# A change to a kernel

A Trainium2 kernel in raw Bass. Each change is traced through the code before it is run; then its result is given, and at the end why.

## The kernel

This version passes the check below. Parts that the changes do not touch are left out, as marked.

~~~python
# ... lines 1 to 4 stand in the diff
F32 = mybir.dt.float32
F32R = mybir.dt.float32r
BF16 = mybir.dt.bfloat16
F16 = mybir.dt.float16
I32 = mybir.dt.int32
ALU = mybir.AluOpType
ACT = mybir.ActivationFunctionType
N = 1250
NT = 10
R = N // NT
E = 20000
D = 512
KT = D // 128
EPS = 1e-5
BLOCKS, HEADS = 4, 4
DH = D // HEADS
QSCALE = float(DH) ** -0.5
# ... lines 22 to 31 left out
NFREQ = 32
NOISE = 16
TWO_PI = 2.0 * np.pi
PI_A = 6.28125
PI_B = float(np.float32(np.float16(TWO_PI - PI_A)))
PI_C = float(np.float32(TWO_PI - PI_A - PI_B))
PI_MAX = 3.1415925
CHUNKS = [(0, 512), (512, 512), (1024, N - 1024)]
def broadcast_rows(row_ap, rows):
    return bass.AP(row_ap.tensor, row_ap.offset, [[0, rows]] + [list(p) for p in row_ap.ap])
def identity(pool, zeroed, done, t):
    pool.memset(t, 0.0).then_inc(zeroed, 1)
# ... lines 44 to 50 stand in the diff
            return ctx.enter_context(nc.sbuf_tensor(name, shape, dt))
        def sem(name):
            return ctx.enter_context(nc.semaphore(name))
# ... lines 54 to 60 stand in the diff
        weight = sb("weight", [R, ET], F32)
        now = sb("group_pair", [R, 3, 2 * GT], F32)
        packed = scratch[:, 0:2 * HALF].bitcast(I32).rearrange("p (b c) -> p b c", b=2)
        parts = scratch[:, 2 * HALF:4 * HALF].bitcast(I32).rearrange("p (b c) -> p b c", b=2)
        ps = ctx.enter_context(nc.psum_tensor("count_ps", [128, 4, 2, 512], F32))
        edges_in, ids_in, counts_zero = sem("edges_in"), sem("ids_in"), sem("counts_zero")
        prep, group_copied, onehots_ready = sem("prep"), sem("group_copied"), sem("onehots_ready")
        ps_filled, ps_drained = sem("ps_filled"), sem("ps_drained")
# ... lines 69 to 71 left out
        with nc.Block() as block:
            @block.sync
            def _(sp):
                sp.dma_start(raw[:, 0, :], src.rearrange("(p t) -> p t", t=ET)).then_inc(edges_in, 16)
                sp.dma_start(raw[:, 1, :], dst.rearrange("(p t) -> p t", t=ET)).then_inc(edges_in, 16)
            @block.gpsimd
            def _(pool):
                pool.iota(ids[:, :], pattern=[[1, N]], base=0, channel_multiplier=0,
                          allow_small_or_imprecise_dtypes=True).then_inc(ids_in, 1)
                pool.sem_inc(ps_drained, 1)
                pool.sem_inc(parts_added, 1)
                for i in range(NT):
                    pool.memset(counts[:, i, :], 0.0).then_inc(counts_zero, 1)
# ... lines 85 to 130 left out
            def _(pe):
                with pe.Fori(0, GROUPS // 2) as p:
                    for half in range(2):
                        pe.wait_ge(onehots_ready, 2 * p + (half + 1))
                        for m in range(NT):
                            k = half * NT + m
                            pe.wait_ge(ps_drained, p * 2 * NT + (max(k - 3, 0) + 1))
                            for t in range(GT):
                                for c, (at, n) in enumerate(split):
                                    last = pe.matmul(ps[0:R, k % 4, c, 0:n], ohs[half][:, t, m * R:(m + 1) * R],
                                                     ohd[:, half, t, at:at + n], start=(t == 0),
                                                     stop=(t == GT - 1))
                            last.then_inc(ps_filled, 1)
            @block.scalar
            def _(act):
                with act.Fori(0, GROUPS // 2) as p:
                    for half in range(2):
                        for m in range(NT):
                            k = half * NT + m
                            act.wait_ge(ps_filled, p * 2 * NT + (k + 1))
                            act.wait_ge(parts_added, p * 2 * NT + (max(k - 1, 0) + 1))
                            act.activation(packed[:, k % 2, 0:H1], ps[0:R, k % 4, 0, 0:H1], ACT.Copy)
                            act.activation(packed[:, k % 2, H1:HALF], ps[0:R, k % 4, 1, 0:HALF - H1],
                                           ACT.Copy).then_inc(ps_drained, 1)
def row_stats(v, x, i, stats, mean_var, done, count):
# ... lines 156 to 162 stand in the diff
    with ctx:
        def sb(name, shape, dt=F32):
            return ctx.enter_context(nc.sbuf_tensor(name, shape, dt))
        def sem(name):
            return ctx.enter_context(nc.semaphore(name))
        xb = sb("xb", [R, NT, D])
        h = sb("h_tile", [R, 2, D])
        hT = sb("hT", [128, KT, N])
# ... lines 171 to 176 left out
        w1r, w1T = sb("w1r", [HID, D]), sb("w1T", [128, KT, HID])
        w2r, w2T = sb("w2r", [LAT, HID]), sb("w2T", [HID, LAT])
        wd1r, wd1T = sb("wd1r", [HID, LAT]), sb("wd1T", [LAT, HID])
# ... lines 180 to 193 stand in the diff
        a_filled, a_drained = sem("a_filled"), sem("a_drained")
        deg_ready, deg_sqrt, dinv_ready = sem("deg_ready"), sem("deg_sqrt"), sem("dinv_ready")
        t_sum, t_ready = sem("t_sum"), sem("t_ready")
# ... lines 197 to 222 stand in the diff
                      .then_inc(x1_stored, 16)
                sp.wait_ge(x1_stored, 16 * NT)
# ... lines 225 to 238 stand in the diff
                v.wait_ge(sqrt_done, 1)
                v.reciprocal(rstd[:, :], rstd[:, :]).then_inc(rstd_done, 1)
                v.wait_ge(rstd_done, 1)
                v.scalar_tensor_tensor(shift[:, :], mean_var[:, :, 0], -1.0, rstd[:, :], ALU.mult,
                                       ALU.mult).then_inc(rstd_done, 1)
                v.wait_ge(d_filled, 1)
                v.tensor_scalar(deg[:, :], psd[0:R, 0, 0:NT], 1.0, None, ALU.add).then_inc(d_drained, 1)
# ... lines 246 to 268 left out
                def aggregate(job, g, t, width, masks):
                    for i in range(NT):
                        k = d_jobs[job] + i
                        v.wait_ge(d_filled, k + 1)
# ... lines 273 to 277 left out
                        if i % 2 == 1:
                            mask(masks[i // 2])
# ... lines 280 to 287 stand in the diff
                    v.wait_ge(d_filled, k + 1)
                    v.wait_ge(x_biased, i + 1)
                    v.tensor_tensor(xb[:, i, :], xb[:, i, :], psd[0:R, k % 4, :], ALU.add)\
                        .then_inc(d_drained, 1)
                    v.wait_ge(d_drained, k + 1)
                    v.bn_stats(stats[:, i, :], xb[:, i, :]).then_inc(x1_ready, 1)
# ... lines 294 to 298 left out
                v.scalar_tensor_tensor(shift[:, :], mean_var[:, :, 0], -1.0, rstd[:, :], ALU.mult,
                                       ALU.mult).then_inc(rstd_done, 1)
            @block.scalar
            def _(act):
                act.dma_start(w1r[:, :], w1).then_inc(w_loaded, 16)
                act.dma_start(w2r[:, :], w2).then_inc(w_loaded, 16)
                act.dma_start(wd1r[:, :], wd1).then_inc(w_loaded, 16)
# ... lines 306 to 311 stand in the diff
                def drain(k, out, rows, cols, func=ACT.Copy, bias=0.0):
                    act.wait_ge(a_filled, k + 1)
                    act.activation(out, psa[0:rows, k % 4, 0:cols], func, bias=bias).then_inc(a_drained, 1)
# ... lines 315 to 319 left out
                for c in range(MC):
                    drain(4 + c, wd3T[:, c, :], 128, D)
                for i in range(NT):
                    if i == 0:
                        act.wait_ge(rstd_done, 2)
                    if i >= 2:
                        act.wait_ge(d_filled, d_jobs["hT"] + i - 1)
                    act.activation(h[:, i % 2, :], xb[:, i, :], ACT.Relu, bias=shift[:, i:i + 1],
# ... lines 328 to 339 stand in the diff
                    drain(a_jobs["y1"] + c, y1T[:, at:at + n], HID, n, ACT.Relu, bd1c[:, 0:1])
                for m in range(MC):
                    for c, (at, n) in enumerate(CHUNKS):
                        drain(a_jobs["y2"] + m * len(CHUNKS) + c, y2T[:, m, at:at + n], 128, n, ACT.Relu,
# ... lines 344 to 346 left out
                for i in range(NT):
                    act.activation(x[:, i, :], xb[:, i, :], ACT.Relu, bias=shift[:, i:i + 1],
                                   scale=rstd[:, i:i + 1])
            @block.tensor
            def _(pe):
                def free_a(k):
# ... lines 353 to 398 left out
                def neighbours(job, g, width):
                    for i in range(NT):
# ... lines 401 to 405 left out
                        last.then_inc(d_filled, 1)
                def transposes(job, t, width, ready):
                    for i in range(NT):
                        k = a_jobs[job] + i
                        free_a(k)
                        pe.wait_ge(t_ready, ready + i + 1)
# ... lines 412 to 420 stand in the diff
                neighbours("agg2", g2, LAT)
                transposes("t2T", t2, LAT, NT)
                pe.wait_ge(a_drained, a_jobs["t2T"] + NT)
                for c, (at, n) in enumerate(CHUNKS):
                    k = a_jobs["y1"] + c
                    free_a(k)
                    pe.matmul(psa[:, k % 4, 0:n], wd1T[:, :], zT[:, at:at + n], start=True, stop=True)\
                        .then_inc(a_filled, 1)
# ... lines 429 to 441 left out
    uses, v_parts, parts, outs, at = {"T": 0, "U": 0}, [], {}, {}, 0
# ... lines 443 to 463 left out
TOP_ITEMS, HEAD_ITEMS, LAST_ITEMS, MLP_ITEMS = 5, 4, 3, 2 * KT
# ... lines 465 to 474 left out
    return b * BLOCK_USES[s] + h * HEAD_USES[s] + u
def in_mlp(s, b, u):
# ... lines 477 to 483 stand in the diff
            return ctx.enter_context(nc.sbuf_tensor("c_" + name, shape, dt))
        def halves(name, shape):
            return sb(name + "h", shape, F32R), sb(name + "l", shape, F32R)
        def sem(name):
            return ctx.enter_context(nc.semaphore("c_" + name))
        def overlay(*tensors):
            with ExitStack() as scope:
                return [scope.enter_context(nc.sbuf_tensor("c_" + n, s, d)) for n, s, d in tensors]
        yTh, yTl = halves("yT", [128, KT, N])
        wqh, wql = halves("wq", [128, KT, DH])
        wkh, wkl = halves("wk", [128, KT, DH])
# ... lines 495 to 501 stand in the diff
        rstd, shift, eps_col = sb("rstd", [R, NT]), sb("shift", [R, NT]), sb("eps_col", [R, 1])
        row_max, neg_max = sb("row_max", [R, NT]), sb("neg_max", [R, NT])
# ... lines 504 to 506 left out
        _, _, _, stage2 = overlay(("before4", [128, KT, N], F32), ("before5", [128, KT, N], F32),
                                  ("before6", [128, 4 * KT, D], F32), ("stage2", [128, D], F32))
        _, _, xn1, yT1 = overlay(("before1", [128, KT, N], F32), ("before2", [128, KT, N], F32),
# ... lines 510 to 518 stand in the diff
        kh, kl = halves("k", [DH, N])
        vh, vl = halves("v", [R, NT, DH])
        vT, = overlay(("vT", [DH, N], F32))
# ... lines 522 to 524 left out
        slot = {"A": ctx.enter_context(nc.psum_tensor("slot_A", [128, 3 * 512], F32)),
                "B": ctx.enter_context(nc.psum_tensor("slot_B", [128, 3 * 512], F32)),
                "T": ctx.enter_context(nc.psum_tensor("slot_T", [128, 512], F32)),
# ... lines 528 to 540 stand in the diff
        max_ready, probs_ready, inv_ready = sem("max_ready"), sem("probs_ready"), sem("inv_ready")
        x1_in, sum_ready, stored = sem("x1_in"), sem("sum_ready"), sem("stored")
        waits_passed = {nc.vector: sem("dve_waits_passed"), nc.sync: sem("sp_waits_passed"),
                        nc.gpsimd: sem("pool_waits_passed")}
        product_banks = (slot["A"][0:R, 0:D], slot["A"][0:R, 512:512 + D])
        scale_banks = ((slot["A"][0:R, 1024:1024 + D], slot["B"][0:R, 0:D]),
# ... lines 547 to 553 stand in the diff
            return b * BLOCK_ITEMS + h * HEAD_ITEMS + (TOP_ITEMS + n)
        mlp_first = TOP_ITEMS + (HEADS - 1) * HEAD_ITEMS + LAST_ITEMS
# ... lines 556 to 568 stand in the diff
                    sp.dma_start(stage[:, :] if t is None else t, w).then_inc(staged, 16)
                def head_matrix(b, h, n, name):
                    matrix(n, p[name].rearrange("b (k p) (h c) -> b h p k c", p=128, h=HEADS)[b, h],
# ... lines 572 to 574 left out
                def head_biases(b, h):
                    for t, w in ((bq, p["bq"]), (bk, p["bk"]), (bv, p["bv"])):
                        w = w.rearrange("b (h c) -> (b h) c", h=HEADS)
                        sp.dma_start(t[:, :], w[bass.ds(b * HEADS + h, 1)].rearrange("a c -> c a"))\
                            .then_inc(head_b_in, 16)
                def row_biases(b, name):
# ... lines 581 to 587 stand in the diff
                    with nc.allow_non_contiguous_dma(reason="a bias of 512 by columns"):
                        sp.dma_start(mb1[:, :], p["m_b1"].rearrange("b (k p) -> b p k", p=128)[b])\
# ... lines 590 to 592 left out
                def body(b, last):
                    with sp.Fori(0, HEADS - 1) as h:
# ... lines 595 to 597 left out
                        sp.wait_ge(drained["A"], in_head("A", b, h, 2) + 1)
                        apart(sp)
                        sp.wait_ge(drained["B"], in_head("B", b, h, 1) + 1)
# ... lines 601 to 608 stand in the diff
                    order = mlp_order(last)
                    for at, (kind, n) in enumerate(order):
                        if kind == "w":
                            before = at - 1 if at > 0 and order[at - 1][0] == "mod" else at
# ... lines 613 to 620 left out
                    if not last:
                        sp.wait_ge(x_biased, b * 2 * NT + 2 * NT)
                        apart(sp)
                        for s in "AB":
# ... lines 625 to 632 stand in the diff
                body(BLOCKS - 1, True)
                for s in "AB":
                    sp.wait_ge(drained[s], in_mlp(s, BLOCKS - 1, 0) + 1)
                sp.dma_start(logc[:, :, 0:D], x_keep.rearrange("(t p) d -> p t d", p=R)).then_inc(x1_in, 16)
# ... lines 637 to 639 left out
                    sp.dma_start(outv[:, i, :], x[:, i, :]).then_inc(stored, 16)
# ... lines 641 to 646 stand in the diff
                def lo(n, dest, hi):
                    pool.wait_ge(hi_split, n + 1)
                    pool.tensor_tensor(dest, stage[:, :], hi.bitcast(F32), ALU.subtract).then_inc(lo_split, 1)
                    pool.wait_ge(lo_split, n + 2)
                def mod_lo(n, c, t=stage):
                    pool.wait_ge(hi_split, n + 1)
                    for q in (1, 3):
                        rows = slice(32 * q, 32 * q + NOISE + 1)
                        last = pool.tensor_tensor(mod_w[rows, c, :], t[rows, :],
                                                  mod_w[rows, c, :].bitcast(F32), ALU.subtract)
                    last.then_inc(lo_split, 1)
                    pool.wait_ge(lo_split, n + 2)
# ... lines 659 to 685 left out
                def body(b, last):
# ... lines 687 to 700 left out
                    for at, (kind, n) in enumerate(mlp_order(last)[PAIRS:]):
# ... lines 702 to 707 left out
                        else:
                            mod_lo(item(b, mlp_first + PAIRS + at), n, stage2)
                    if not last:
                        norm(b + 1, 0, lambda n: top_weights(b + 1, n))
# ... lines 712 to 718 stand in the diff
                with pool.Fori(0, BLOCKS - 1) as b:
# ... lines 720 to 722 left out
            def _(v):
# ... lines 724 to 784 left out
                    v.scalar_tensor_tensor(kl[:, at:at + n], slot["A"][:, at:at + n], bk[:, 0:1],
                                           kh[:, at:at + n].bitcast(F32), ALU.add, ALU.subtract)\
# ... lines 787 to 811 left out
                    v.scalar_tensor_tensor(ql[:, :], slot["B"][:, 0:N], bq[:, 0:1], qh[:, :].bitcast(F32),
                                           ALU.add, ALU.subtract).then_inc(drained["B"], 1)
# ... lines 814 to 842 left out
                        add_tiles({"A": in_head("A", b, h, 7), "B": in_head("B", b, h, 6)})
# ... lines 844 to 861 left out
            def _(act):
                def hi(dest, loads, sem_in, t=stage):
                    act.wait_ge(sem_in, loads)
                    act.activation(dest, t[:, :], ACT.Copy).then_inc(hi_split, 1)
                matrices = BLOCK_ITEMS - 4
                def matrix_hi(b, n, dest, h=None):
                    count = b * matrices * 16 + (16 * (n + 1))
                    if h is not None:
# ... lines 870 to 876 stand in the diff
                    for t in range(NT + 3):
# ... lines 878 to 882 left out
                        if 0 <= i < NT:
                            act.wait_ge(shift_ready, b * 2 * NT + (ln * NT + i + 1))
                            act.activation(xn[ln][:, i % XN, :], x[:, i, :], ACT.Identity, bias=shift[:, i:i + 1],
                                           scale=rstd[:, i:i + 1]).then_inc(xn_ready, 1)
# ... lines 887 to 969 left out
                def body(b, last):
# ... lines 971 to 978 left out
                    for m in range(KT):
# ... lines 980 to 984 left out
                        act.activation(uph[:, m, :], slot[s][:, 0:N], ACT.Copy).then_inc(up_hi, 1)
                        for kind, n in (order[PAIRS:PAIRS + 2], order[PAIRS + 2:PAIRS + 3], order[PAIRS + 3:], [])[m]:
                            if kind == "w":
                                mlp_weights(b, n)
                            else:
# ... lines 990 to 997 stand in the diff
                body(BLOCKS - 1, True)
            @block.tensor
            def _(pe):
                def free(s, u):
                    pe.wait_ge(drained[s], u + 1)
                def product(ps, w, src, start, stop):
                    (wh, wl), (sh, sl) = w, src
                    pe.matmul(ps, wh, sh, start=start, stop=False)
                    pe.matmul(ps, wh, sl, start=False, stop=False)
                    return pe.matmul(ps, wl, sh, start=False, stop=stop)
# ... lines 1008 to 1165 left out
                norm(0, 0, None)
                stage_done(0, 0)
# ... lines 1168 to 1257 stand in the diff
def build(nc, ap, out):
    x_keep = nc.dram_tensor("x1_keep", [N, D], F32, kind="Internal").ap()
    ctx = ExitStack()
    with ctx:
        def sb(name, shape, dt=F32):
            return ctx.enter_context(nc.sbuf_tensor(name, shape, dt))
# ... lines 1264 to 1277 stand in the diff
    import concourse.bacc as bacc
    from concourse.bass_utils import run_bass_kernel_spmd
# ... lines 1280 to 1289 left out
~~~

## The check

Each version is built for the chip and then run in the instruction-level simulator with its race detector on. The run must end, and the outputs must be finite and agree with the reference within bounds. A version can fail by a data race, a semaphore race, a deadlock, NaN or inf, wrong values, a read of memory that it has not written, or a refusal by the build. The simulator fills memory that was never written with NaN and refuses most reads of bytes that still belong to an earlier tile. The race detector takes semaphore waits and drains, with what follows from them, as order. Queue order serves between TensorE's matmuls and transposes, except in the row-tile case below; on another engine it does not order a compute instruction's write after an earlier compute instruction's read, whatever the distance. It also counts as data races, when nothing orders them, two engines on one PSUM bank and 32-partition quadrant, reads included; two matmuls from different row tiles of one tiling mode into one bank and quadrant; and two Pool instructions in which different Q7 cores both read or both write the same 16 partitions, the cores being counted from each operand's start partition. A wait on an engine's compute instruction covers its earlier compute instructions. Most reads of SBUF or PSUM bytes last written under another tensor's name are refused, padding included.

## Change 1, to the kernel above

~~~diff
--- before.py
+++ after.py
@@ -1,4 +1,5 @@
 from contextlib import ExitStack
+from types import SimpleNamespace
 import numpy as np
 import concourse.bass as bass
 from concourse import mybir
@@ -44,7 +45,7 @@
     pool.wait_ge(zeroed, 1)
     pool.affine_select(out=t, in_=t, compare_op=ALU.not_equal, fill=1.0, base=0,
                        pattern=[[-1, 128]], channel_multiplier=1).then_inc(done, 1)
-def count_edges(nc, src, dst, counts, onehot_a, scratch):
+def count_edges(nc, src, dst, counts, onehot_a, ids, scratch):
     ctx = ExitStack()
     with ctx:
         def sb(name, shape, dt):
@@ -54,7 +55,6 @@
         onehot_b = sb("onehot_b", [R, GT, N], BF16)
         ohs = [onehot_a, onehot_b[:, :, :]]
         ohd = sb("onehot_dst", [R, 2, GT, HPITCH], BF16)
-        ids = sb("ids", [R, N], F16)
         raw = sb("raw_edges", [R, 2, ET], I32)
         ends = sb("edge_ends", [R, 2, ET], F32)
         upper = sb("upper_half", [R, ET], F32)
@@ -156,7 +156,104 @@
     v.bn_stats(stats[:, i, :], x[:, i, :]).then_inc(done, 1)
     v.wait_ge(done, count + 1)
     v.bn_aggr(mean_var[:, i, :], stats[:, i, :]).then_inc(done, 1)
-def gcn_layer(nc, x_in, w1, b1, w2, b2, wd1, bd1, wd2, bd2, wd3, bd3, x_keep, x, counts, logc, ident):
+def embed_noise(nc, ctx, noise, p, condh, scratch, ring, filled, drained, z_fill, c_fill):
+    def sb(name, shape, dt=F32):
+        return ctx.enter_context(nc.sbuf_tensor("e_" + name, shape, dt))
+    def sem(name):
+        return ctx.enter_context(nc.semaphore("e_" + name))
+    F2 = 2 * NFREQ
+    ph, turns, turns_i = scratch[0:F2, 0:N], scratch[0:F2, N:2 * N], scratch[0:F2, 2 * N:3 * N].bitcast(I32)
+    z, e = scratch[0:NOISE, N:2 * N], scratch[0:NOISE, 3 * N:4 * N]
+    cond = scratch[0:32, 2 * N:3 * N]
+    freq, offset, start = sb("freq", [F2, 1]), sb("offset", [F2, 1]), sb("start", [F2, 1])
+    rest = scratch[:, 4 * N:]
+    fw1, fw2 = rest[0:F2, 0:NOISE], rest[0:NOISE, NOISE:2 * NOISE]
+    fb1, fb2 = rest[0:NOISE, 2 * NOISE:2 * NOISE + 1], rest[0:NOISE, 2 * NOISE + 1:2 * NOISE + 2]
+    neg_fb1 = sb("neg_fb1", [NOISE, 1])
+    loaded, consts, cond_ones, step = sem("cond_loaded"), sem("cond_consts"), sem("cond_ones"), sem("cond_step")
+    sin_done, silu_done = sem("sin_done"), sem("silu_done")
+    steps = [0]
+    def load(sp):
+        sp.dma_start(ph, broadcast_rows(noise.rearrange("n a -> (n a)"), F2)).then_inc(loaded, 16)
+        sp.dma_start(fw1, p["f_w1"]).then_inc(loaded, 16)
+        sp.dma_start(fw2, p["f_w2"]).then_inc(loaded, 16)
+        sp.dma_start(fb1, p["f_b1"].rearrange("(p a) -> p a", a=1)).then_inc(loaded, 16)
+        sp.dma_start(fb2, p["f_b2"].rearrange("(p a) -> p a", a=1)).then_inc(loaded, 16)
+    def constants(pool):
+        for half in range(2):
+            at = slice(half * NFREQ, (half + 1) * NFREQ)
+            pool.iota(freq[at, :], pattern=[[0, 1]], base=1, channel_multiplier=1,
+                      allow_small_or_imprecise_dtypes=True).then_inc(consts, 1)
+            pool.memset(offset[at, :], 0.25 * half).then_inc(consts, 1)
+            pool.memset(start[at, :], float(np.pi / 2) * half).then_inc(consts, 1)
+            pool.wait_ge(consts, 3 * half + 3)
+    def ones_row(pool):
+        pool.wait_ge(step, 11)
+        pool.memset(cond, 0.0).then_inc(cond_ones, 1)
+        pool.wait_ge(cond_ones, 1)
+        pool.affine_select(out=cond, in_=cond, compare_op=ALU.not_equal, fill=1.0,
+                           base=-NOISE, pattern=[[0, N]], channel_multiplier=1).then_inc(cond_ones, 1)
+    def link(v, instruction):
+        steps[0] += 1
+        instruction.then_inc(step, 1)
+        v.wait_ge(step, steps[0])
+    def angles(v):
+        v.wait_ge(consts, 6)
+        v.wait_ge(loaded, 80)
+        link(v, v.tensor_scalar(freq[:, :], freq[:, :], float(np.float32(TWO_PI / 16)), None, ALU.mult))
+        link(v, v.tensor_scalar(ph, ph, freq[:, 0:1], None, ALU.mult))
+        link(v, v.tensor_scalar(turns, ph, float(1 / TWO_PI), offset[:, 0:1], ALU.mult, ALU.add))
+        link(v, v.tensor_copy(turns_i, turns))
+        link(v, v.tensor_copy(turns, turns_i))
+        for part in (PI_A, PI_B, PI_C):
+            link(v, v.scalar_tensor_tensor(ph, turns, -part, ph, ALU.mult, ALU.add))
+        link(v, v.tensor_scalar(ph, ph, start[:, 0:1], None, ALU.add))
+        link(v, v.tensor_scalar(ph, ph, PI_MAX, -PI_MAX, ALU.min, ALU.max))
+        link(v, v.tensor_scalar(neg_fb1[:, :], fb1, -1.0, None, ALU.mult))
+    def sine(act):
+        act.wait_ge(step, 11)
+        act.activation(ph, ph, ACT.Sin).then_inc(sin_done, 1)
+    def product(pe, w, src, ready, fill, free):
+        pe.wait_ge(ready, 1)
+        for c, (at, m) in enumerate(CHUNKS):
+            free(fill + c)
+            pe.matmul(ring[0:NOISE, (fill + c) % 4, 0:m], w, src[:, at:at + m], start=True, stop=True)\
+                .then_inc(filled, 1)
+    def first_product(pe, free):
+        product(pe, fw1, ph, sin_done, z_fill, free)
+    def second_product(pe, free):
+        product(pe, fw2, e, silu_done, c_fill, free)
+    def sigmoid_parts(act):
+        for c, (at, m) in enumerate(CHUNKS):
+            k = z_fill + c
+            act.wait_ge(filled, k + 1)
+            act.activation(z[:, at:at + m], ring[0:NOISE, k % 4, 0:m], ACT.Identity, bias=fb1[:, 0:1])
+            act.activation(e[:, at:at + m], ring[0:NOISE, k % 4, 0:m], ACT.Exp, bias=neg_fb1[:, 0:1], scale=-1.0)\
+                .then_inc(drained, 1)
+    def silu(v):
+        v.wait_ge(drained, z_fill + len(CHUNKS))
+        link(v, v.tensor_scalar(e, e, 1.0, None, ALU.add))
+        link(v, v.reciprocal(e, e))
+        v.tensor_tensor(e, z, e, ALU.mult).then_inc(silu_done, 1)
+    def with_bias(act):
+        act.wait_ge(cond_ones, 2)
+        for c, (at, m) in enumerate(CHUNKS):
+            k = c_fill + c
+            act.wait_ge(filled, k + 1)
+            act.activation(cond[0:NOISE, at:at + m], ring[0:NOISE, k % 4, 0:m], ACT.Identity, bias=fb2[:, 0:1])\
+                .then_inc(drained, 1)
+    def halves(v):
+        v.wait_ge(drained, c_fill + len(CHUNKS))
+        v.wait_ge(cond_ones, 2)
+        for q in (0, 1):
+            link(v, v.tensor_copy(condh[32 * q:32 * q + 32, :], cond[0:32, :]))
+        for q in (2, 3):
+            link(v, v.tensor_tensor(condh[32 * q:32 * q + 32, :], cond[0:32, :],
+                                    condh[0:32, :].bitcast(F32), ALU.subtract))
+    return SimpleNamespace(load=load, constants=constants, ones_row=ones_row, angles=angles, sine=sine,
+                           first_product=first_product, second_product=second_product,
+                           sigmoid_parts=sigmoid_parts, silu=silu, with_bias=with_bias, halves=halves)
+def gcn_layer(nc, noise, noise_params, condh, x_in, w1, b1, w2, b2, wd1, bd1, wd2, bd2, wd3, bd3, x_keep, x, counts, logc, ident):
     HID, LAT, DEC = w1.shape[0], w2.shape[0], wd2.shape[0]
     MC = DEC // 128
     ctx = ExitStack()
@@ -180,14 +277,14 @@
         wd2r, wd2T = sb("wd2r", [128, MC, HID]), sb("wd2T", [HID, DEC])
         wd3r, wd3T = sb("wd3r", [128, KT, DEC]), sb("wd3T", [128, MC, D])
         b1c, b2c, bd1c, bd2c = sb("b1c", [HID, 1]), sb("b2c", [LAT, 1]), sb("bd1c", [HID, 1]), sb("bd2c", [128, MC])
-        bd3b = sb("bd3b", [R, D])
+        bd3b = h[:, 0, :]
         eps_col = sb("eps_col", [R, 1])
         stats, mean_var = sb("stats", [R, NT, 6]), sb("mean_var", [R, NT, 2])
         rstd, shift = sb("rstd", [R, NT]), sb("shift", [R, NT])
         ones, deg, dinv = sb("ones", [R, 1]), sb("deg", [R, NT]), sb("dinv", [R, NT])
         psd = ctx.enter_context(nc.psum_tensor("ring_dve", [128, 4, 512], F32))
         psa = ctx.enter_context(nc.psum_tensor("ring_act", [128, 4, 512], F32))
-        x_loaded, w_loaded, b_loaded = sem("x_loaded"), sem("w_loaded"), sem("b_loaded")
+        x_loaded, w_loaded, b_loaded, bd3_loaded = sem("x_loaded"), sem("w_loaded"), sem("b_loaded"), sem("bd3_loaded")
         ones_in, zeroed, ident_in = sem("ones_in"), sem("ident_zeroed"), sem("ident_in")
         stats_done, sqrt_done, rstd_done, h_ready = sem("stats_done"), sem("sqrt_done"), sem("rstd_done"), sem("h_ready")
         d_filled, d_drained = sem("d_filled"), sem("d_drained")
@@ -197,26 +294,32 @@
         x_biased, x1_ready, x1_stored = sem("x_biased"), sem("x1_ready"), sem("x1_stored")
         log_in, log_done, log_masked = sem("log_in"), sem("log_done"), sem("log_masked")
         a_jobs = {"w": 0}
-        a_jobs["t1T"] = 4 + MC
-        a_jobs["t2T"] = a_jobs["t1T"] + NT
+        a_jobs["z"] = 4 + MC
+        a_jobs["t1T"] = a_jobs["z"] + len(CHUNKS)
+        a_jobs["c"] = a_jobs["t1T"] + NT
+        a_jobs["t2T"] = a_jobs["c"] + len(CHUNKS)
         a_jobs["y1"] = a_jobs["t2T"] + NT
         a_jobs["y2"] = a_jobs["y1"] + len(CHUNKS)
         a_end = a_jobs["y2"] + MC * len(CHUNKS)
         d_jobs = {"deg": 0, "hT": 1}
         for at, name in enumerate(["hw1", "agg1", "hw2", "agg2", "y3"]):
             d_jobs[name] = NT + 1 + at * NT
+        cond = embed_noise(nc, ctx, noise, noise_params, condh, x.rearrange("p t d -> p (t d)"), psa,
+                           a_filled, a_drained, a_jobs["z"], a_jobs["c"])
         with nc.Block() as block:
             @block.sync
             def _(sp):
+                cond.load(sp)
                 xv = x_in.rearrange("(t p) d -> p t d", p=R)
                 for i in range(NT):
                     sp.dma_start(xb[:, i, :], xv[:, i, :]).then_inc(x_loaded, 16)
-                sp.dma_start(bd3b[:, :], broadcast_rows(bd3, R)).then_inc(b_loaded, 16)
                 sp.dma_start(b1c[:, :], b1.rearrange("(p a) -> p a", a=1)).then_inc(b_loaded, 16)
                 sp.dma_start(b2c[:, :], b2.rearrange("(p a) -> p a", a=1)).then_inc(b_loaded, 16)
                 sp.dma_start(bd1c[:, :], bd1.rearrange("(p a) -> p a", a=1)).then_inc(b_loaded, 16)
                 with nc.allow_non_contiguous_dma(reason="a bias of 256"):
                     sp.dma_start(bd2c[:, :], bd2.rearrange("(m p) -> p m", p=128)).then_inc(b_loaded, 16)
+                sp.wait_ge(d_filled, d_jobs["hT"] + NT)
+                sp.dma_start(bd3b, broadcast_rows(bd3, R)).then_inc(bd3_loaded, 16)
                 for i in range(NT):
                     sp.wait_ge(x1_ready, i + 1)
                     sp.dma_start(x_keep.rearrange("(t p) d -> p t d", p=R)[:, i, :], xb[:, i, :])\
@@ -225,14 +328,17 @@
             @block.gpsimd
             def _(pool):
                 pool.memset(ones[:, :], 1.0).then_inc(ones_in, 1)
+                cond.constants(pool)
                 pool.memset(eps_col[:, :], EPS).then_inc(ones_in, 1)
                 identity(pool, zeroed, ident_in, ident)
-                pool.wait_ge(b_loaded, 80)
+                cond.ones_row(pool)
+                pool.wait_ge(bd3_loaded, 16)
                 for i in range(NT):
                     pool.wait_ge(h_ready, i + 1)
-                    pool.tensor_tensor(xb[:, i, :], xb[:, i, :], bd3b[:, :], ALU.add).then_inc(x_biased, 1)
+                    pool.tensor_tensor(xb[:, i, :], xb[:, i, :], bd3b, ALU.add).then_inc(x_biased, 1)
             @block.vector
             def _(v):
+                cond.angles(v)
                 for i in range(NT):
                     v.wait_ge(x_loaded, 160)
                     row_stats(v, xb, i, stats, mean_var, stats_done, 2 * i)
@@ -280,8 +386,10 @@
                 scale_rows("hw1", g1, HID)
                 for i in range(NT):
                     v.tensor_scalar(logc[:, i, :], counts[:, i, :], 1.0, None, ALU.max).then_inc(log_in, 1)
+                cond.silu(v)
                 aggregate("agg1", g1, t1, HID, range(0, NT // 2))
                 scale_rows("hw2", g2, LAT)
+                cond.halves(v)
                 aggregate("agg2", g2, t2, LAT, range(NT // 2, NT))
                 for i in range(NT):
                     k = d_jobs["y3"] + i
@@ -306,6 +414,7 @@
                 act.dma_start(wd2r[:, :, :], wd2.rearrange("(m p) k -> p m k", p=128)).then_inc(w_loaded, 16)
                 act.dma_start(wd3r[:, :, :], wd3.rearrange("(m p) k -> p m k", p=128)).then_inc(w_loaded, 16)
                 act.wait_ge(ones_in, 2)
+                cond.sine(act)
                 def root(variance_count):
                     act.wait_ge(stats_done, variance_count)
                     act.activation(rstd[:, :], mean_var[:, :, 1], ACT.Sqrt, bias=eps_col[:, 0:1]).then_inc(sqrt_done, 1)
@@ -328,12 +437,14 @@
                                    scale=rstd[:, i:i + 1]).then_inc(h_ready, 1)
                 act.wait_ge(d_drained, 1)
                 act.activation(deg[:, :], deg[:, :], ACT.Sqrt).then_inc(deg_sqrt, 1)
+                cond.sigmoid_parts(act)
                 for i in range(NT):
                     act.wait_ge(log_in, i + 1)
                     act.activation(logc[:, i, :], logc[:, i, :], ACT.Ln).then_inc(log_done, 1)
-                act.wait_ge(b_loaded, 80)
+                act.wait_ge(b_loaded, 64)
                 for i in range(NT):
                     drain(a_jobs["t1T"] + i, rT[:, i * R:(i + 1) * R], HID, R, ACT.Relu, b1c[:, 0:1])
+                cond.with_bias(act)
                 for i in range(NT):
                     drain(a_jobs["t2T"] + i, zT[:, i * R:(i + 1) * R], LAT, R, ACT.Identity, b2c[:, 0:1])
                 for c, (at, n) in enumerate(CHUNKS):
@@ -412,9 +523,11 @@
                         pe.transpose(psa[0:width, k % 4, 0:R], t[:, i, :], ident[0:R, 0:R])\
                             .then_inc(a_filled, 1)
                 rows("hw1", lambda c: hT[:, c, :], lambda c: w1T[:, c, :], HID, KT)
+                cond.first_product(pe, free_a)
                 pe.wait_ge(d_drained, d_jobs["hw1"] + NT)
                 neighbours("agg1", g1, HID)
                 transposes("t1T", t1, HID, 0)
+                cond.second_product(pe, free_a)
                 pe.wait_ge(a_drained, a_jobs["t1T"] + NT)
                 rows("hw2", lambda c: rT[:, :], lambda c: w2T[:, :], LAT, 1)
                 pe.wait_ge(d_drained, d_jobs["hw2"] + NT)
@@ -477,7 +590,7 @@
     return b * BLOCK_USES[s] + (HEADS_USES[s] + u)
 def score_slot(i):
     return ("B", 1 + i // 2) if i % 2 == 0 else ("A", 2 + i // 2)
-def transformer(nc, noise, p, x_keep, out, x, logc, ident):
+def transformer(nc, condh, p, x_keep, out, x, logc, ident):
     ctx = ExitStack()
     with ctx:
         def sb(name, shape, dt=F32):
@@ -495,7 +608,6 @@
         wvh, wvl = halves("wv", [128, KT, DH])
         stage = sb("stage", [128, D])
         mod_w = sb("mod_w", [128, 2, D], F32R)
-        condh = sb("cond_parts", [128, N], F32R)
         bq, bk, bv = sb("bq", [DH, 1]), sb("bk", [DH, 1]), sb("bv", [DH, 1])
         row_bias, mb1 = sb("row_bias", [R, D]), sb("mb1", [128, KT])
         stats, mean_var = sb("stats", [R, NT, 6]), sb("mean_var", [R, NT, 2])
@@ -510,9 +622,6 @@
                                  ("xn1", [R, XN, D], F32), ("yT1", [128, 2, KT, R], F32))
         _, xn2, yT2 = overlay(("before3", [128, KT, N], F32), ("xn2", [R, XN, D], F32), ("yT2", [128, 2, KT, R], F32))
         xn, yT_tile = (xn1, xn2), (yT1, yT2)
-        angle, turn, turn_i, hidden, cond = overlay(
-            ("angle", [2 * NFREQ, N], F32), ("turn", [2 * NFREQ, N], F32), ("turn_i", [2 * NFREQ, N], I32),
-            ("hidden", [NOISE, N], F32), ("cond", [32, N], F32))
         probsTh, probsTl = halves("probsT", [R, NT, 2 * R])
         probs = sb("probs", [R, 2, N])
         qh, ql = halves("q", [DH, N])
@@ -528,13 +637,15 @@
                 "U": ctx.enter_context(nc.psum_tensor("slot_U", [128, 512], F32))}
         filled = {s: sem(f"slot_{s}_filled") for s in "ABTU"}
         drained = {s: sem(f"slot_{s}_drained") for s in "ABTU"}
-        staged, mod_staged, hi_split, lo_split = sem("staged"), sem("mod_staged"), sem("weight_hi"), sem("weight_lo")
+        mod_staged = sem("scale_weights_staged"), sem("bias_weights_staged")
+        staged, hi_split, lo_split = sem("staged"), sem("weight_hi"), sem("weight_lo")
         head_b_in, mlp_b_in, row_bias_in = sem("head_biases_in"), sem("mlp_bias_in"), sem("row_bias_in")
         product_filled, product_drained = sem("product_filled"), sem("product_drained")
         scale_filled, y_ready = sem("scale_filled"), sem("y_ready")
         stats_done, var_ready, root_done = sem("stats_done"), sem("var_ready"), sem("root_done")
         inv_root, shift_ready, xn_ready = sem("inv_root"), sem("shift_ready"), sem("xn_ready")
         x_biased, scaled, stage2_cleared = sem("x_biased"), sem("scaled"), sem("stage2_cleared")
+        cleared = sem("cleared")
         yT_filled, yT_taken, yT_lo, q_hi, k_hi, v_hi, probsT_hi, oT_hi, up_hi = (
             sem(n) for n in ("yT_filled", "yT_taken", "yT_lo", "q_hi", "k_hi", "v_hi", "probsT_hi", "oT_hi", "up_hi"))
         k_part, k_lo, up_relu = sem("k_part_filled"), sem("k_lo"), sem("up_relu")
@@ -547,7 +658,6 @@
                        (slot["B"][0:R, 512:512 + D], slot["B"][0:R, 1024:1024 + D]))
         def apart(engine):
             engine.sem_inc(waits_passed[engine], 1)
-        embed_noise(nc, noise, p, cond, condh, stage, eps_col, slot, angle, turn, turn_i, hidden)
         def item(b, n):
             return b * BLOCK_ITEMS + n
         def head_item(b, h, n):
@@ -556,13 +666,13 @@
         with nc.Block() as block:
             @block.sync
             def _(sp):
-                def mod_weights(b, n, w, bias, t=stage):
+                def mod_weights(b, n, c, w, bias, t=stage):
                     sp.wait_ge(lo_split, n + 1)
                     apart(sp)
-                    for c in range(4):
-                        sp.dma_start(t[32 * c:32 * c + NOISE, :], p[w][b]).then_inc(mod_staged, 16)
-                        sp.dma_start(t[32 * c + NOISE:32 * c + NOISE + 1, :], p[bias][bass.ds(b, 1)])\
-                            .then_inc(mod_staged, 16)
+                    for q in range(4):
+                        sp.dma_start(t[32 * q:32 * q + NOISE, :], p[w][b]).then_inc(mod_staged[c], 16)
+                        sp.dma_start(t[32 * q + NOISE:32 * q + NOISE + 1, :], p[bias][bass.ds(b, 1)])\
+                            .then_inc(mod_staged[c], 16)
                 def matrix(n, w, t=None):
                     sp.wait_ge(lo_split, n + 1)
                     apart(sp)
@@ -581,7 +691,7 @@
                     sp.dma_start(row_bias[:, :], p[name][bass.ds(b, 1)].to_broadcast([R, D]))\
                         .then_inc(row_bias_in, 16)
                 def mod1(b, n, c, t):
-                    mod_weights(b, n, ("s1_w", "b1_w")[c], ("s1_b", "b1_b")[c], t)
+                    mod_weights(b, n, c, ("s1_w", "b1_w")[c], ("s1_b", "b1_b")[c], t)
                 def top(b):
                     row_biases(b, "bo")
                     head_biases(b, 0)
@@ -601,8 +711,8 @@
                         apart(sp)
                         head_biases(b, h + 1)
                     head_out_matrix(b, HEADS - 1, head_item(b, HEADS - 1, 0))
-                    mod_weights(b, head_item(b, HEADS - 1, 1), "s2_w", "s2_b")
-                    mod_weights(b, head_item(b, HEADS - 1, 2), "b2_w", "b2_b")
+                    mod_weights(b, head_item(b, HEADS - 1, 1), 0, "s2_w", "s2_b")
+                    mod_weights(b, head_item(b, HEADS - 1, 2), 1, "b2_w", "b2_b")
                     sp.wait_ge(x_biased, b * 2 * NT + NT)
                     apart(sp)
                     row_biases(b, "m_b2")
@@ -625,8 +735,9 @@
                             sp.wait_ge(drained[s], in_mlp(s, b, 2) + 1)
                             apart(sp)
                         top(b + 1)
+                sp.wait_ge(cleared, 3)
                 mod1(0, 0, 0, stage)
-                mod1(0, 1, 1, stage)
+                mod1(0, 0, 1, stage2)
                 top(0)
                 with sp.Fori(0, BLOCKS - 1) as b:
                     body(b, False)
@@ -641,6 +752,9 @@
                 sp.wait_ge(stored, 16 * NT)
             @block.gpsimd
             def _(pool):
+                pool.memset(eps_col[:, :], EPS).then_inc(cleared, 1)
+                pool.memset(stage[:, :], 0.0).then_inc(cleared, 1)
+                pool.memset(stage2[:, :], 0.0).then_inc(cleared, 1)
                 for s in "ABTU":
                     pool.sem_inc(drained[s], 1)
                 pool.sem_inc(lo_split, 1)
@@ -712,7 +826,7 @@
                         for i in range(NT):
                             add_bias(b + 1, 0, i)
                 mod_lo(0, 0)
-                mod_lo(1, 1)
+                mod_lo(1, 1, stage2)
                 norm(0, 0, lambda n: top_weights(0, n))
                 for i in range(NT):
                     add_bias(0, 0, i)
@@ -870,7 +984,7 @@
                         count = b * matrices * 16 + h * HEAD_ITEMS * 16 + (16 * (3 + n + 1))
                     hi(dest, count, staged)
                 def mod_hi(b, n, t=stage):
-                    hi(mod_w[:, n % 2, :], b * 4 * 128 + 128 * (n + 1), mod_staged, t)
+                    hi(mod_w[:, n % 2, :], b * 256 + 128 * (n // 2 + 1), mod_staged[n % 2], t)
                 def flat(t):
                     return t[:, :, :].rearrange("p k c -> p (k c)")
                 def norm(b, ln, between):
@@ -990,8 +1104,9 @@
                                 mod_hi(b + 1, n, stage2)
                     if not last:
                         norm(b + 1, 0, lambda n: top_weights(b + 1, n))
+                act.wait_ge(cleared, 3)
                 mod_hi(0, 0)
-                mod_hi(0, 1)
+                mod_hi(0, 1, stage2)
                 norm(0, 0, lambda n: top_weights(0, n))
                 with act.Fori(0, BLOCKS - 1) as b:
                     body(b, False)
@@ -1168,90 +1283,6 @@
                 with pe.Fori(0, BLOCKS - 1) as b:
                     body(b, False)
                 body(BLOCKS - 1, True)
-def embed_noise(nc, noise, p, cond, condh, stage, eps_col, slot, ph, turns, turns_i, e):
-    ctx = ExitStack()
-    with ctx:
-        def sb(name, shape, dt=F32):
-            return ctx.enter_context(nc.sbuf_tensor("e_" + name, shape, dt))
-        def sem(name):
-            return ctx.enter_context(nc.semaphore("e_" + name))
-        F2 = 2 * NFREQ
-        ph, turns, turns_i, e = ph[:, :], turns[:, :], turns_i[:, :], e[:, :]
-        freq, offset, start = sb("freq", [F2, 1]), sb("offset", [F2, 1]), sb("start", [F2, 1])
-        fw1, fb1, fw2, fb2 = sb("fw1", [F2, NOISE]), sb("fb1", [NOISE, 1]), sb("fw2", [NOISE, NOISE]), sb("fb2", [NOISE, 1])
-        neg_fb1 = sb("neg_fb1", [NOISE, 1])
-        loaded, consts, step = sem("cond_loaded"), sem("cond_consts"), sem("cond_step")
-        sin_done, z_done, e_done, silu_done, c_done = (sem(n) for n in ("sin_done", "z_done", "e_done", "silu_done", "c_done"))
-        with nc.Block() as block:
-            @block.sync
-            def _(sp):
-                sp.dma_start(ph, broadcast_rows(noise.rearrange("n a -> (n a)"), F2)).then_inc(loaded, 16)
-                sp.dma_start(fw1[:, :], p["f_w1"]).then_inc(loaded, 16)
-                sp.dma_start(fw2[:, :], p["f_w2"]).then_inc(loaded, 16)
-                sp.dma_start(fb1[:, :], p["f_b1"].rearrange("(p a) -> p a", a=1)).then_inc(loaded, 16)
-                sp.dma_start(fb2[:, :], p["f_b2"].rearrange("(p a) -> p a", a=1)).then_inc(loaded, 16)
-            @block.gpsimd
-            def _(pool):
-                for half in range(2):
-                    at = slice(half * NFREQ, (half + 1) * NFREQ)
-                    pool.iota(freq[at, :], pattern=[[0, 1]], base=1, channel_multiplier=1,
-                              allow_small_or_imprecise_dtypes=True).then_inc(consts, 1)
-                    pool.memset(offset[at, :], 0.25 * half).then_inc(consts, 1)
-                    pool.memset(start[at, :], float(np.pi / 2) * half).then_inc(consts, 1)
-                    pool.wait_ge(consts, 3 * half + 3)
-                pool.memset(eps_col[:, :], EPS).then_inc(consts, 1)
-                pool.memset(stage[:, :], 0.0).then_inc(consts, 1)
-                pool.memset(cond[:, :], 0.0).then_inc(consts, 1)
-                pool.wait_ge(consts, 9)
-                pool.affine_select(out=cond[:, :], in_=cond[:, :], compare_op=ALU.not_equal, fill=1.0,
-                                   base=-NOISE, pattern=[[0, N]], channel_multiplier=1).then_inc(consts, 1)
-            @block.vector
-            def _(v):
-                n = [0]
-                def link(instruction):
-                    n[0] += 1
-                    instruction.then_inc(step, 1)
-                    v.wait_ge(step, n[0])
-                v.wait_ge(consts, 10)
-                v.wait_ge(loaded, 80)
-                link(v.tensor_scalar(freq[:, :], freq[:, :], float(np.float32(TWO_PI / 16)), None, ALU.mult))
-                link(v.tensor_scalar(ph, ph, freq[:, 0:1], None, ALU.mult))
-                link(v.tensor_scalar(turns, ph, float(1 / TWO_PI), offset[:, 0:1], ALU.mult, ALU.add))
-                link(v.tensor_copy(turns_i, turns))
-                link(v.tensor_copy(turns, turns_i))
-                for part in (PI_A, PI_B, PI_C):
-                    link(v.scalar_tensor_tensor(ph, turns, -part, ph, ALU.mult, ALU.add))
-                link(v.tensor_scalar(ph, ph, start[:, 0:1], None, ALU.add))
-                link(v.tensor_scalar(ph, ph, PI_MAX, -PI_MAX, ALU.min, ALU.max))
-                link(v.tensor_scalar(neg_fb1[:, :], fb1[:, :], -1.0, None, ALU.mult))
-                v.wait_ge(e_done, 1)
-                link(v.tensor_scalar(e, e, 1.0, None, ALU.add))
-                link(v.reciprocal(e, e))
-                v.scalar_tensor_tensor(e, slot["A"][0:NOISE, 0:N], fb1[:, 0:1], e, ALU.add, ALU.mult)\
-                    .then_inc(silu_done, 1)
-                v.wait_ge(c_done, 1)
-                link(v.tensor_scalar(cond[0:NOISE, :], slot["B"][0:NOISE, 0:N], fb2[:, 0:1], None, ALU.add))
-                for q in (0, 1):
-                    link(v.tensor_copy(condh[32 * q:32 * q + 32, :], cond[0:32, :]))
-                for q in (2, 3):
-                    link(v.tensor_tensor(condh[32 * q:32 * q + 32, :], cond[0:32, :],
-                                         condh[0:32, :].bitcast(F32), ALU.subtract))
-            @block.scalar
-            def _(act):
-                act.wait_ge(step, 11)
-                act.activation(ph, ph, ACT.Sin).then_inc(sin_done, 1)
-                act.wait_ge(z_done, 1)
-                act.activation(e, slot["A"][0:NOISE, 0:N], ACT.Exp, bias=neg_fb1[:, 0:1], scale=-1.0)\
-                    .then_inc(e_done, 1)
-            @block.tensor
-            def _(pe):
-                pe.wait_ge(loaded, 80)
-                for w, src, ps, before, after in ((fw1, ph, slot["A"], sin_done, z_done),
-                                                  (fw2, e, slot["B"], silu_done, c_done)):
-                    pe.wait_ge(before, 1)
-                    for at, m in CHUNKS:
-                        last = pe.matmul(ps[0:NOISE, at:at + m], w[:, :], src[:, at:at + m], start=True, stop=True)
-                    last.then_inc(after, 1)
 PARAMS = ["f_w1", "f_b1", "f_w2", "f_b2", "s1_w", "s1_b", "b1_w", "b1_b", "wq", "bq", "wk", "bk", "wv", "bv",
           "wo", "bo", "s2_w", "s2_b", "b2_w", "b2_b", "m_w1", "m_b1", "m_w2", "m_b2"]
 GCN_PARAMS = ["W1", "b1", "W2", "b2", "Wd1", "bd1", "Wd2", "bd2", "Wd3", "bd3"]
@@ -1264,14 +1295,18 @@
         ident = sb("ident", [128, 128])
         x = sb("x", [R, NT, D])
         logc = sb("logc", [R, NT, N])
+        with nc.sbuf_tensor("ids", [R, N], F16) as ids:
+            pass
+        condh = sb("cond_parts", [128, N], F32R)
+        gnn = {n: ap["L1_gnn_" + n] for n in PARAMS}
         with nc.sbuf_tensor("counts", [R, NT, N], F32) as counts:
             onehot_a = logc[:, :, :].rearrange("p t n -> p (t n)")[:, 0:GT * N // 2].bitcast(BF16)\
                 .rearrange("p (t n) -> p t n", t=GT)
-            count_edges(nc, ap["src"], ap["dst"], counts[:, :, :], onehot_a,
+            count_edges(nc, ap["src"], ap["dst"], counts[:, :, :], onehot_a, ids,
                         x[:, :, :].rearrange("p t d -> p (t d)"))
-            gcn_layer(nc, ap["x"], *(ap["L0_gnn_" + n] for n in GCN_PARAMS), x_keep, x[:, :, :],
+            gcn_layer(nc, ap["node_vec1"], gnn, condh[:, :], ap["x"], *(ap["L0_gnn_" + n] for n in GCN_PARAMS), x_keep, x[:, :, :],
                       counts[:, :, :], logc[:, :, :], ident[:, :])
-        transformer(nc, ap["node_vec1"], {n: ap["L1_gnn_" + n] for n in PARAMS}, x_keep, out,
+        transformer(nc, condh[:, :], gnn, x_keep, out,
                     x[:, :, :], logc[:, :, :], ident[:, :])
 INPUTS = ["x", "src", "dst", "node_vec1"] + ["L0_gnn_" + n for n in GCN_PARAMS] + ["L1_gnn_" + n for n in PARAMS]
 def kernel(**inputs):
~~~

### Trace

1. Hunks in order.
- The import adds `SimpleNamespace`.
- `count_edges` takes `ids` as an argument.
- A new `embed_noise` returns per-engine pieces. Its scratch is `x`, its PSUM is `psa`, and it counts on `a_filled` and `a_drained`.
- `gcn_layer` makes `bd3b` a view of `h[:, 0, :]`, adds `bd3_loaded`, and lowers `b_loaded` from 80 to 64. It renumbers `a_jobs` with "z" and "c", and each engine calls its piece.
- `transformer` loses `condh`, the five overlays and the old `embed_noise`. `mod_staged` becomes two semaphores, `cleared` is new, and the first bias weights go through `stage2`.
- `build` places `ids` and `condh` at one address.

2. Scratch layout in `x`, viewed as 125 by 5120. `ph` is columns 0 to 1249. `turns` and `z` are 1250 to 2499, `turns_i` and `cond` 2500 to 3749, and `e` 3750 to 4999. `rest` has 120 columns: `fw1` 0:16, `fw2` 16:32, `fb1` 32, `fb2` 33. Everything fits. The aliases are `z` on `turns` and `cond` on `turns_i`.

3. Does anything overwrite an alias too early? In `angles`, the links are freq 1, ph 2, turns 3, turns_i 4, turns 5, three parts 6 to 8, start 9, clamp 10, neg_fb1 11. `turns_i` is last read at 5 and `turns` at 8. Pool does `pool.wait_ge(step, 11)` before the memset of `cond`. ScalarE does `act.wait_ge(step, 11)` in `sine`, ahead of any write of `z`. Each link also waits for its own count before the next VectorE instruction, so the in-place updates are ordered.

4. Loads and constants. Five DMAs raise `loaded` to 80 and VectorE waits for 80. `fw1`, `fw2`, `fb1` and `fb2` reach PE and ScalarE through step 11 and `sin_done`. Pool raises `consts` to 6 before its first wait on `step`, and VectorE needs only 6, so no cycle forms there. All these scratch bytes carry the name of `x` and are written before they are read; `e` and `z` are filled over all three `CHUNKS`.

5. Ring numbering. `bd2` is "a bias of 256", so MC is 2, z is 6, t1T 9, c 19, t2T 22 and y1 32. PE issues weights, z, t1T, c, t2T, y1. ScalarE drains weights, z (`sigmoid_parts`), t1T, c (`with_bias`), t2T, y1. The two orders agree. Fills 6, 7, 8 use banks 2, 3, 0 with at most 512 columns, one PSUM bank each. The two activations on one bank share one increment, on the later one, and a wait on it covers the earlier one. The body of `free_a` is left out; the call passes the same kind of index as the other jobs do.

6. Can the engines now wait in a circle? `first_product` follows `hw1`, whose drains by VectorE need `dinv`, which comes from the deg Sqrt on ScalarE; that Sqrt stands before `sigmoid_parts`. VectorE issues all `log_in` increments before `cond.silu(v)`, which waits for `a_drained` 9. ScalarE reaches 9 in `sigmoid_parts`, ahead of the log loop. PE gives `z` before `agg1`. No circle.

`second_product` needs `silu_done`, which VectorE gives before `agg1`. `halves` waits for `a_drained` 22, after `scale_rows("hw2")`. PE issues the c fills before `hw2`, and ScalarE drains them after t1T. `with_bias` also needs `cond_ones` 2, and Pool gives it before it stops at `bd3_loaded`. It drains.

7. Conditioning values. `z` is the product plus `fb1`, `e` is exp(-product - fb1), then 1 + e, its reciprocal, and times `z`: the same silu. `cond` rows 0 to 15 are biased products, row 16 is one, rows 17 to 31 zero. `halves` writes four quadrants of `condh`; the subtracting pair reads both inputs from partition 0, so the quadrant hazard that the Trainium skill's VectorE page describes does not arise.

8. Does the final `x[:, i, :]` write of ScalarE race with the scratch readers, its own reads of `fb2` included? `with_bias` increments `a_drained`, VectorE waits on it in `halves`, and its link waits close the reads of `cond`. The later VectorE statistics end in `rstd_done`. The ScalarE lines just before the write are left out, but the activation uses the `rstd` and `shift` that this increment announces. PE's read of `e` precedes its fill of c, which ScalarE awaited.

9. `bd3b` over slot 0 of `h`. SP waits `d_jobs["hT"] + NT`, which is 11: deg is 1 and ten hT fills follow. The existing reuse wait, `d_jobs["hT"] + i - 1`, shows that each h tile's transposes give one increment. At 11 every h tile has been read, and PE read them after ScalarE wrote them. Pool reads under `bd3_loaded` 16, after that one DMA. SP stalls only ahead of the `x1_ready` loop, which nothing needs earlier. The remaining bias DMAs number four, so `b_loaded` 64 is right.

10. `ids` and `condh`. `ids` is 2500 bytes and `condh` 5000, at the same start. `ids` is written and read inside the count block; `condh` is first written in `halves`, in the later block, and covers all 128 partitions before the transformer reads it. Each read meets bytes of its own name.

11. Start of the transformer. Pool clears `eps_col`, `stage`, `stage2`, giving `cleared` 3; SP and ScalarE both wait for 3. `mod1(0, 0, 0, stage)` and `mod1(0, 0, 1, stage2)` both wait `lo_split` 1, which Pool's `sem_inc` gives. The 16 DMAs may now be in flight together, and a shared count would be met by the wrong ones; the split semaphores count 128 each. For block b the waits are b·256 + 128 for n = 0 and 1, and b·256 + 256 for n = 2 and 3. Block 1 starts at 384. The callers pass c as 0 for scale and 1 for bias, which agrees with n % 2.

12. `stage2` shares bytes with tensors of the body. At the start ScalarE reads it in `mod_hi(0, 1, stage2)` and Pool in `mod_lo(1, 1, stage2)`, then `norm(0, 0)` follows. The loop's tail has the same sequence, with `mod_hi(b + 1, n, stage2)` followed by `norm(b + 1, 0)`. Pool's read ends before its `lo_split` wait returns. The next item into `stage` needs `lo_split` 3, after both. The overlay's remaining consumers are left out.

13. Space. The count stage grows by 2500 bytes; the GCN stage grows by 5000 less 2048 plus four columns. GT, HPITCH and several widths are left out, so no total can be formed. This is the main open risk.

14. Weighing. No printed line yields a fault. The riskiest new access is `x` as scratch under the final ReLU, closed by `a_drained` into VectorE and on to `rstd_done`. Second is `bd3b` over `h`, closed by `sp.wait_ge(d_filled, d_jobs["hT"] + NT)`. A refusal for space would be met first if anything fails. The forecast is a pass.

Verdict before the run: it passes the check (chance of passing: 82 in 100).

### Result

The version passed the check.

## Why change 1 passed

A near version failed with a semaphore race:

~~~text
SemaphoreRace: Activation (I-5501) waits for semaphore $151 c_mod_staged >= 128, which can be met by SP (I-2647) (incremented it to 16), SP (I-2648) (incremented it to 32), SP (I-2649) (incremented it to 48), SP (I-2650) (incremented it to 64), SP (I-2651) (incremented it to 80), SP (I-2652) (incremented it to 96), SP (I-2653) (incremented it to 112), SP (I-2654) (incremented it to 128) and also by SP (I-2651) (incremented it to 80), SP (I-2652) (incremented it to 96), SP (I-2653) (incremented it to 112), SP (I-2654) (incremented it to 128), SP (I-2657) (incremented it to 144), SP (I-2658) (incremented it to 160), SP (I-2659) (incremented it to 176), SP (I-2660) (incremented it to 192): on h [cut]
~~~

From that version to this one:

~~~diff
--- before.py
+++ after.py
@@ -638,5 +638,6 @@
         filled = {s: sem(f"slot_{s}_filled") for s in "ABTU"}
         drained = {s: sem(f"slot_{s}_drained") for s in "ABTU"}
-        staged, mod_staged, hi_split, lo_split = sem("staged"), sem("mod_staged"), sem("weight_hi"), sem("weight_lo")
+        mod_staged = sem("scale_weights_staged"), sem("bias_weights_staged")
+        staged, hi_split, lo_split = sem("staged"), sem("weight_hi"), sem("weight_lo")
         head_b_in, mlp_b_in, row_bias_in = sem("head_biases_in"), sem("mlp_bias_in"), sem("row_bias_in")
         product_filled, product_drained = sem("product_filled"), sem("product_drained")
@@ -666,11 +667,11 @@
             @block.sync
             def _(sp):
-                def mod_weights(b, n, w, bias, t=stage):
+                def mod_weights(b, n, c, w, bias, t=stage):
                     sp.wait_ge(lo_split, n + 1)
                     apart(sp)
-                    for c in range(4):
-                        sp.dma_start(t[32 * c:32 * c + NOISE, :], p[w][b]).then_inc(mod_staged, 16)
-                        sp.dma_start(t[32 * c + NOISE:32 * c + NOISE + 1, :], p[bias][bass.ds(b, 1)])\
-                            .then_inc(mod_staged, 16)
+                    for q in range(4):
+                        sp.dma_start(t[32 * q:32 * q + NOISE, :], p[w][b]).then_inc(mod_staged[c], 16)
+                        sp.dma_start(t[32 * q + NOISE:32 * q + NOISE + 1, :], p[bias][bass.ds(b, 1)])\
+                            .then_inc(mod_staged[c], 16)
                 def matrix(n, w, t=None):
                     sp.wait_ge(lo_split, n + 1)
@@ -691,5 +692,5 @@
                         .then_inc(row_bias_in, 16)
                 def mod1(b, n, c, t):
-                    mod_weights(b, n, ("s1_w", "b1_w")[c], ("s1_b", "b1_b")[c], t)
+                    mod_weights(b, n, c, ("s1_w", "b1_w")[c], ("s1_b", "b1_b")[c], t)
                 def top(b):
                     row_biases(b, "bo")
@@ -711,6 +712,6 @@
                         head_biases(b, h + 1)
                     head_out_matrix(b, HEADS - 1, head_item(b, HEADS - 1, 0))
-                    mod_weights(b, head_item(b, HEADS - 1, 1), "s2_w", "s2_b")
-                    mod_weights(b, head_item(b, HEADS - 1, 2), "b2_w", "b2_b")
+                    mod_weights(b, head_item(b, HEADS - 1, 1), 0, "s2_w", "s2_b")
+                    mod_weights(b, head_item(b, HEADS - 1, 2), 1, "b2_w", "b2_b")
                     sp.wait_ge(x_biased, b * 2 * NT + NT)
                     apart(sp)
@@ -984,5 +985,5 @@
                     hi(dest, count, staged)
                 def mod_hi(b, n, t=stage):
-                    hi(mod_w[:, n % 2, :], b * 4 * 128 + 128 * (n + 1), mod_staged, t)
+                    hi(mod_w[:, n % 2, :], b * 256 + 128 * (n // 2 + 1), mod_staged[n % 2], t)
                 def flat(t):
                     return t[:, :, :].rearrange("p k c -> p (k c)")
~~~

The riskiest place is the start of the transformer. SP issues `mod1(0, 0, 0, stage)` and `mod1(0, 0, 1, stage2)` back to back. Both wait for `lo_split` 1, which Pool's `sem_inc` supplies, so two sets of eight DMAs can be in flight together.

The near version counted both sets on one `mod_staged`. Its message says the wait `c_mod_staged >= 128` can be met by I-2647 to I-2654, the eight DMAs of the first set. It can also be met by I-2651 to I-2654 with I-2657 to I-2660, which are likely four DMAs of the second set. ScalarE could then read `stage` while I-2647 to I-2650 had not landed.

The passing version makes `mod_staged` a pair. Each set increments `mod_staged[c]`, and `mod_hi` waits on `mod_staged[n % 2]` for `b * 256 + 128 * (n // 2 + 1)`. For b = 0 and n = 0 or 1 that is 128, which only its own eight DMAs can supply.

The kernel before the change used one semaphore safely here, because its second set waited for `lo_split` 2, after the first had been consumed. The deciding rule comes from the message; the DMA page of the Trainium skill agrees, reporting stale reads when two DMAs in flight share a semaphore. The near version on a chip: not run.

The trace in hindsight. The forecast was right. Step 11 decided it: it saw that the 16 DMAs may be in flight together, that a shared count would be met by the wrong ones, and that the pair counts 128 each. Recounted and correct: waits of 128, 256 and 384, `a_jobs` 6, 9, 19, 22, 32, and 11 for `bd3b`.

Steps 8 and 12 lean on left-out lines (ScalarE's wait before the last ReLU, the remaining users of `stage2`), and step 11's "The callers pass c as 0 for scale and 1 for bias" also covers calls that are not printed. The pass settles those doubts and step 13's space doubt for this check. Step 14 ranked the scratch in `x` as riskiest, although the near version broke at the staging semaphore.

To carry over. When a change lets a second set of DMAs start before the first has landed, check whether both sets increment one semaphore. If so, an intermediate wait can be met by the wrong DMAs; giving each set its own count, or holding the second set back until the first has been consumed, cures that.
